# Normalised input, top-k attention and local windowed transformer branches, joined residually

A Trainium2 kernel in raw Bass, and a series of changes to it. Each change is traced through the code, then its result is given.

`front` normalises the tokens and projects queries, keys and values, and `topk_attention` then handles 32 (batch, head) groups of eight query tiles each. It is software-pipelined in periods. In period n PE computes the scores of group n+2 and turns the probabilities of group n-1, ACT evacuates scores, counts signs and takes exponentials, DVE searches the threshold of group n+1 and finishes group n, and Pool masks queries and copies value heads. Scores live in SBUF in two group slots `S[:, g]`, PSUM is split by bank between scores, transposes and context, and rows that the search cannot settle are flagged for `repair`. `local_transformer` runs the second branch and `join` adds both to the input. Ordering between engines inside a block is by hand-written semaphores; on DVE, `Steps` counts an engine's own instructions so that a dependent one can wait for its producer.

## The inputs

The reference program's inputs, by name, type and shape:

~~~text
L0_attn_x: float32 [2, 1024, 128]
L0_attn_qkv_w: float32 [384, 128]
L0_attn_qkv_b: float32 [384]
L0_attn_out_w: float32 [128, 128]
L0_attn_out_b: float32 [128]
L0_ffn_Wqkv: float32 [6, 128, 3072]
L0_ffn_q_scale: float32 [6, 64]
L0_ffn_k_scale: float32 [6, 64]
L0_ffn_Wo: float32 [6, 1024, 128]
L0_ffn_ln_g: float32 [6, 128]
L0_ffn_ln_b: float32 [6, 128]
L0_ffn_W1: float32 [6, 128, 682]
L0_ffn_b1: float32 [6, 682]
L0_ffn_W2: float32 [6, 341, 128]
L0_ffn_b2: float32 [6, 128]
~~~

## The kernel

This version passes the check below. Parts that the changes do not touch are left out, as marked.

~~~python
from contextlib import ExitStack
import concourse.bass as bass
from concourse import mybir
F32 = mybir.dt.float32
BF16 = mybir.dt.bfloat16
I32 = mybir.dt.int32
ALU = mybir.AluOpType
ACT = mybir.ActivationFunctionType
AX = mybir.AxisListType
ds = bass.ds
SKIP_A = False
FORCE = []
SKIP_B = False
P = 128
BANK = 512
EPS = 1e-5
B, T = 2, 1024
TOK = B * T
TILES = TOK // P
HEADS, HD = 16, 8
K_TOP = int(0.7 * T)
FILL = -10000.0
GROUPS = B * HEADS
QT = T // P
HALF = QT // 2
KBLK = T // P
UNITS = GROUPS * QT
SC = 2.0 ** -40
EXP_SCALE = HD ** -0.5 / SC
Z = -0.5221
DENSITY = 0.3481
WINDOW = 8
SQRT_BITS = float(0x1fbd1df5)
NEXT_UP = 2.0 ** -24 * 1.0001
class Steps:
    def __init__(self, eng, sem, base=0):
        self.eng, self.sem, self.base, self.n = eng, sem, base, 0
    def did(self, ins):
        self.n += 1
        ins.then_inc(self.sem, 1)
    def wait(self):
        self.eng.wait_ge(self.sem, self.base + self.n)
def front(nc, ctx, A, M):
    sb = lambda n, s, d=F32: ctx.enter_context(nc.sbuf_tensor(n, s, d))
    sem = lambda n: ctx.enter_context(nc.semaphore(n))
    ps = M["ps"]
    with ExitStack() as own:
        osb = lambda n, s, d=F32: own.enter_context(nc.sbuf_tensor(n, s, d))
# ... lines 49 to 71 left out
        G = TOK // BANK
# ... lines 73 to 76 left out
            def _(sp):
                loads = [(x0, A["x_t"]), (w, A["a_w"]), (bq, A["a_bq"]), (bk, A["a_bk"]), (bv, A["a_bv"]),
                         (M["hmask"], A["c_hmask"]), (M["ident"], A["c_ident"]), (M["iota8"], A["c_iota8"])]
                for t, a in loads:
                    sp.dma_start(t[:], a).then_inc(s_ld, 16)
                for name in ("pt_out", "pv_done", "ctx_out"):
                    sp.sem_inc(M[name], 2)
                sp.wait_ge(s_ld, 16 * len(loads))
                sp.nop().then_inc(s_end, 1)
            @block.vector
            def _(dve):
                nc.vector.memset(M["mean_w"][:], 1.0 / P).then_inc(s_set, 1)
                nc.vector.memset(M["eps"][:], EPS).then_inc(s_set, 1)
                nc.vector.memset(M["xa"][:], 0.0).then_inc(s_set, 1)
                nc.vector.memset(M["vh"][:], 1.0).then_inc(s_set, 1)
                nc.vector.memset(M["flags"][:], 0.0).then_inc(s_set, 1)
                dve.wait_ge(s_end, 1)
                nc.vector.tensor_scalar(bqs[:], bq[:], SC, None, ALU.mult).then_inc(s_set, 1)
                for g in range(G):
                    dve.wait_ge(s_mean, g + 1)
                    nc.vector.tensor_tensor(col(xc, g), col(x0, g), bank(g), ALU.subtract).then_inc(s_xc, 1)
                for g in range(G):
                    dve.wait_ge(s_sd, g + 1)
                    nc.vector.reciprocal(col(sq, g), col(sq, g)).then_inc(s_rs, 1)
                    dve.wait_ge(s_rs, g + 1)
                    nc.vector.tensor_tensor(col(xn, g), col(xc, g), col(sq, g), ALU.mult).then_inc(s_xn, 1)
                for g in range(G):
                    dve.wait_ge(s_v, 4 * g + 4)
                    nc.vector.tensor_tensor(
                        M["v"][:, 4 * g:4 * g + 4, :], bank(g).rearrange("p (t f) -> p t f", t=4),
                        bv[:].unsqueeze(1).to_broadcast([P, 4, P]), ALU.add).then_inc(s_ve, 1)
            @block.tensor
            def _(pe):
                pe.wait_ge(s_end, 1)
                pe.wait_ge(s_set, 1)
                for g in range(G):
                    nc.tensor.matmul(bank(g), M["mean_w"][:], col(x0, g), start=True, stop=True).then_inc(s_mean, 1)
                for g in range(G):
                    pe.wait_ge(s_sq, g + 1)
                    nc.tensor.matmul(bank(4 + g), M["mean_w"][:], col(sq, g), start=True, stop=True).then_inc(s_var, 1)
                for g in range(G):
                    pe.wait_ge(s_xn, g + 1)
                    nc.tensor.matmul(bank(g), w[:, 0:P], col(xn, g), start=True, stop=True).then_inc(s_qk, 1)
                    nc.tensor.matmul(bank(4 + g), w[:, P:2 * P], col(xn, g), start=True, stop=True).then_inc(s_qk, 1)
                for t in range(TILES):
                    if t % 4 == 0:
                        pe.wait_ge(s_qke, 2 * (t // 4) + 2)
                    nc.tensor.matmul(ps[:, P * t:P * (t + 1)], xn[:, P * t:P * (t + 1)], w[:, 2 * P:3 * P],
                                     start=True, stop=True).then_inc(s_v, 1)
            @block.scalar
            def _(act):
                act.wait_ge(s_set, 6)
                for g in range(G):
                    act.wait_ge(s_xc, g + 1)
                    nc.scalar.activation(col(sq, g), col(xc, g), ACT.Square).then_inc(s_sq, 1)
                for g in range(G):
                    act.wait_ge(s_var, g + 1)
                    nc.scalar.activation(col(sq, g), bank(4 + g), ACT.Sqrt, bias=M["eps"][:]).then_inc(s_sd, 1)
                for g in range(G):
                    act.wait_ge(s_qk, 2 * g + 2)
                    nc.scalar.activation(col(M["q_t"], g), bank(g), ACT.Identity, bias=bqs[:], scale=SC).then_inc(s_qke, 1)
                    nc.scalar.activation(col(M["k_t"], g), bank(4 + g), ACT.Identity, bias=bk[:]).then_inc(s_qke, 1)
            @block.gpsimd
            def _(pool):
                for g in range(G):
                    pool.wait_ge(s_xn, g + 1)
                    if g == 0:
                        pool.wait_ge(s_set, 3)
                    b, at = g * BANK // T, g * BANK % T
                    nc.gpsimd.tensor_copy(M["xa"][:, b, 1 + at:1 + at + BANK], col(xn, g))
def topk_attention(nc, ctx, M):
    ps = M["ps"]
    sem = lambda n: ctx.enter_context(nc.semaphore(n))
# ... lines 150 to 152 left out
    s_ev = sem("scores_in_sbuf")
    s_nt = sem("threshold_ready")
    s_ct = sem("count_ready")
    s_mx = sem("exp_bias_ready")
# ... lines 157 to 161 left out
    s_pt = sem("probs_t_ready")
    s_h = sem("dve_head_steps")
    s_t = sem("dve_tail_steps")
    s_c = sem("dve_context_steps")
    s_pe, s_pv, s_cx = (M[n] for n in ("pt_out", "pv_done", "ctx_out"))
    with ExitStack() as own:
        sb = lambda n, s, d=F32: own.enter_context(nc.sbuf_tensor(n, s, d))
        S = sb("scores", [P, 2, QT, T])
        E = sb("exps", [P, QT, T])
        U = sb("signed", [P, 4, T])
        Y = sb("pushed", [P, 2, T])
        PT = sb("probs_t", [P, 2, KBLK, P])
# ... lines 174 to 176 left out
        st = lambda n: sb(n, [P, 2, QT])
        tot, cnt, mx, nb = (st(n) for n in ("row_sum", "count", "row_max", "exp_bias"))
        pt = sb("points", [P, 2, 4, 2, QT])
        step, diff, diff2 = (sb(n, [P, 2, QT]) for n in ("step", "diff", "diff_far"))
        sig, tmp = sb("sigma", [P, QT]), sb("tmp", [P, QT])
        cross = sb("crossed", [P, 2, QT], I32)
        side, sgn, x, nud, idx, idx2 = (st(n) for n in ("side", "sgn", "signed_thr", "nudged", "idx", "idx_next"))
        thr, num, kth, nxt, bad, tmp2 = (st(n) for n in ("thr", "exact_num", "kth", "next_value", "bad", "off"))
        bn = sb("bn", [P, 2, QT, 6])
        top8 = sb("top8", [P, QT, 8])
        hit = sb("hit", [P, QT, 8])
        pick = sb("pick", [P, QT, 8])
        rden = sb("rden", [P, QT])
        def within(n):
            return not isinstance(n, int) or 0 <= n < GROUPS
        def scores(pe, n, g):
            b = n // HEADS
            pe.wait_ge(s_qm, n + 1)
            for j in range(QT):
                if not (isinstance(n, int) and 8 * n + j < 2):
                    pe.wait_ge(s_ev, QT * n + j - 1)
                for h in range(2):
                    mm = nc.tensor.matmul(ps[:, BANK * (2 * (j % 2) + h):BANK * (2 * (j % 2) + h + 1)],
                                          qm[:, g, P * j:P * (j + 1)],
                                          M["k_t"][:, ds(b * T + BANK * h, BANK)], start=True, stop=True)
                mm.then_inc(s_sc, 1)
        def probs_t(pe, n, j):
            pe.wait_ge(s_p, QT * n + j + 1)
            for h in range(2):
                pe.wait_ge(s_pe, 2 * QT * n + 2 * j + h + 1)
                for c in range(4):
                    mm = nc.tensor.transpose(ps[:, BANK * (4 + h) + P * c:BANK * (4 + h) + P * (c + 1)],
                                             E[:, j, P * (4 * h + c):P * (4 * h + c + 1)], M["ident"][:])
                mm.then_inc(s_pt, 1)
        def pv(pe, n, g, j):
            if j == 0:
                pe.wait_ge(s_vh, n + 1)
            if j == 0:
                pe.wait_ge(s_cx, n + 2)
            pe.wait_ge(s_pe, 2 * QT * n + 2 * j + 4)
            o = BANK * (6 + j // HALF) + 16 * (j % HALF)
            for c in range(KBLK):
                mm = nc.tensor.matmul(ps[:, o:o + HD + 1], PT[:, j % 2, c, :], M["vh"][:, g, c, :],
                                      start=(c == 0), stop=(c == KBLK - 1))
            mm.then_inc(s_pv, 1)
        def pe_tail(pe, n, g):
            probs_t(pe, n, 0)
            for j in range(QT):
                if j + 1 < QT:
                    probs_t(pe, n, j + 1)
                pv(pe, n, g, j)
        def evacuate(act, n, g):
            for j in range(QT):
                if not (isinstance(n, int) and n < 2):
                    act.wait_ge(s_p, QT * n - 2 * QT + j + 1)
                act.wait_ge(s_sc, QT * n + j + 1)
                nc.scalar.activation(S[:, g, j, :], ps[:, 2 * BANK * (j % 2):2 * BANK * (j % 2 + 1)], ACT.Identity,
                                     accum_out=tot[:, g, j:j + 1]).then_inc(s_ev, 1)
        def count(act, n, g, k, tiles):
            if tiles[0] == 0:
                act.wait_ge(s_nt, 4 * n + k + 1)
                if not (isinstance(n, int) and n + k == 0):
                    act.wait_ge(s_ct, 3 * n + k)
            for j in tiles:
                ins = nc.scalar.activation(junk_a[:, j, :], S[:, g, j, :], ACT.Sign, bias=pt[:, g, k, 0, j:j + 1],
                                           accum_out=cnt[:, g, j:j + 1])
            if tiles[-1] == QT - 1:
                ins.then_inc(s_ct, 1)
        def exps(act, n, g, j):
            act.wait_ge(s_mx, n + 1)
            nc.scalar.activation(E[:, j, :], S[:, g, j, :], ACT.Exp, bias=nb[:, g, j:j + 1],
                                 scale=EXP_SCALE).then_inc(s_ex, 1)
        def evacuate_t(act, n, j):
            act.wait_ge(s_pv, QT * n + j + 1)
            for h in range(2):
                act.wait_ge(s_pt, 2 * QT * n + 2 * j + h + 1)
                nc.scalar.activation(PT[:, j % 2, 4 * h:4 * h + 4, :], ps[:, BANK * (4 + h):BANK * (5 + h)],
                                     ACT.Identity).then_inc(s_pe, 1)
        def signed(act, n, g, tiles):
            for j in tiles:
                act.wait_ge(s_sg, n + 1)
                if not (isinstance(n, int) and n == 0 and j < 4):
                    act.wait_ge(s_yp, QT * n + j - 3)
                nc.scalar.activation(U[:, j % 4, :], S[:, g, j, :], ACT.Identity, scale=sgn[:, g, j:j + 1]).then_inc(s_u, 1)
        SIGN = 3
        BESIDE = (((0, 3),), ((0, 3),), ((0, 2), (SIGN, 2)), ((SIGN, 2), (1, 1)), ((1, 3), (SIGN, 2)),
                  ((1, 3), (SIGN, 2), (1, 1)), ((2, 3),), ((2, 5),))
        def act_period(act, n, g):
            done = [0, 0, 0, 0]
            for j in range(QT):
                if within(n - 1):
                    evacuate_t(act, n - 1, j)
                if within(n):
                    exps(act, n, g, j)
                for k, m in BESIDE[j]:
                    tiles = range(done[k], done[k] + m)
                    if k == SIGN and within(n):
                        signed(act, n, g, tiles)
                    if k != SIGN and within(n + 1):
                        count(act, n + 1, 1 - g, k, tiles)
                    done[k] += m
            if within(n + 2):
                evacuate(act, n + 2, g)
        V = nc.vector
        def first_threshold(dve, own_, n, g):
            for j in range(QT):
                dve.wait_ge(s_ev, QT * n + j + 1)
                ins = V.bn_stats(bn[:, g, j, :], S[:, g, j, 0:P])
            own_.did(ins)
            own_.wait()
            own_.did(V.tensor_tensor(sig[:], bn[:, g, :, 2], bn[:, g, :, 5], ALU.add))
            own_.wait()
            own_.did(V.tensor_scalar(sig[:].bitcast(I32), sig[:].bitcast(I32), 0.5,
                                     SQRT_BITS - 3.5 * 2 ** 23, ALU.mult, ALU.add))
            own_.wait()
            own_.did(V.tensor_scalar(tmp[:], sig[:], -Z, None, ALU.mult))
            own_.did(V.tensor_scalar(step[:, 0, :], sig[:], 1.0 / (2 * T * DENSITY), None, ALU.mult))
            own_.did(V.memset(step[:, 1, :], 1.0))
            own_.wait()
            V.scalar_tensor_tensor(out=pt[:, g, 0, 0, :], in0=tot[:, g, :], scalar=-1.0 / T, in1=tmp[:],
                                   op0=ALU.mult, op1=ALU.add).then_inc(s_nt, 1)
        def next_threshold(dve, own_, n, g, k):
            new, old = pt[:, g, k], pt[:, g, max(k - 1, 0)]
            dve.wait_ge(s_ct, 3 * n + k + 1)
# ... lines 301 to 317 left out
            own_.did(V.reciprocal(tmp[:], step[:, 1, :]))
            own_.wait()
            own_.did(V.tensor_tensor(tmp[:], tmp[:], step[:, 0, :], ALU.mult))
            own_.wait()
            own_.did(V.tensor_tensor(tmp[:], tmp[:], pt[:, g, k, 1, :], ALU.mult))
            own_.wait()
            V.tensor_tensor(pt[:, g, k + 1, 0, :], pt[:, g, k, 0, :], tmp[:], ALU.subtract).then_inc(s_nt, 1)
        def row_max(dve, own_, n, g):
            for j in range(QT):
                ins = V.tensor_reduce(mx[:, g, j:j + 1], S[:, g, j, :], AX.X, ALU.max)
            own_.did(ins)
            own_.wait()
            V.tensor_scalar(nb[:, g, :], mx[:, g, :], -EXP_SCALE, None, ALU.mult).then_inc(s_mx, 1)
        def exact_count(dve, own_, n, g):
            c = slice(0, QT)
            own_.did(V.tensor_scalar(thr[:, g, c], pt[:, g, 3, 0, c], -1.0, None, ALU.mult))
            own_.wait()
            for j in range(QT):
                ins = V.tensor_scalar(junk_d[:, j, :], S[:, g, j, :], thr[:, g, j:j + 1], None, ALU.is_ge, ALU.add,
                                      accum_out=num[:, g, j:j + 1])
            own_.did(ins)
            own_.wait()
            own_.did(V.tensor_scalar(side[:, g, c], num[:, g, c], K_TOP - 0.5, None, ALU.is_ge))
            own_.wait()
            V.tensor_scalar(sgn[:, g, c], side[:, g, c], -2.0, 1.0, ALU.mult, ALU.add).then_inc(s_sg, 1)
            dve.wait_ge(s_sg, n + 1)
            own_.did(V.tensor_tensor(x[:, g, c], sgn[:, g, c], thr[:, g, c], ALU.mult))
            own_.did(V.scalar_tensor_tensor(out=idx[:, g, c], in0=num[:, g, c], scalar=K_TOP - 0.5, in1=sgn[:, g, c],
                                            op0=ALU.subtract, op1=ALU.mult))
            own_.wait()
            own_.did(V.scalar_tensor_tensor(out=nud[:, g, c], in0=x[:, g, c], scalar=-1.0, in1=x[:, g, c],
# ... lines 349 to 376 left out
        def hits(g, at):
            return V.tensor_tensor(hit[:], M["iota8"][:].unsqueeze(1).to_broadcast([P, QT, 8]),
                                   at[:, g, :].unsqueeze(2).to_broadcast([P, QT, 8]), ALU.is_equal)
        def select(dve, own_, n, g):
            own_.did(hits(g, idx))
            own_.wait()
# ... lines 383 to 388 left out
        def flag_step(own_, n, g, step):
            bad_if = lambda value, bound, op: V.scalar_tensor_tensor(
                out=bad[:, g, :], in0=value[:, g, :], scalar=bound, in1=bad[:, g, :], op0=op, op1=ALU.add)
            if step == 0:
                own_.did(hits(g, idx2))
                own_.did(V.tensor_scalar(bad[:, g, :], tot[:, g, :], -(2.0 ** -2), None, ALU.is_lt))
            elif step == 1:
                own_.did(V.tensor_tensor(pick[:], hit[:], top8[:], ALU.mult))
                own_.did(V.tensor_tensor(tmp2[:, g, :], idx[:, g, :], side[:, g, :], ALU.subtract))
            elif step == 2:
                own_.did(V.tensor_reduce(nxt[:, g, :], pick[:], AX.X, ALU.add))
                own_.did(bad_if(tmp2, WINDOW - 1.5, ALU.is_gt))
            elif step == 3:
                own_.did(V.tensor_tensor(nxt[:, g, :], kth[:, g, :], nxt[:, g, :], ALU.is_equal))
                own_.did(bad_if(mx, 2.0 ** -13, ALU.is_gt))
            elif step == 4:
                own_.did(bad_if(nxt, 0.5, ALU.is_gt))
            elif step == 5:
                own_.did(bad_if(mx, 0.9 * FILL / EXP_SCALE, ALU.is_lt))
            elif step == 6:
                own_.did(V.scalar_tensor_tensor(out=M["flags"][:, ds(QT * n, QT)], in0=x[:, g, :],
                                                scalar=0.0, in1=bad[:, g, :], op0=ALU.is_equal, op1=ALU.add))
# ... lines 411 to 416 left out
                own_.wait()
        def context(dve, own_, n):
            b, h = n // HEADS, n % HEADS
            dve.wait_ge(s_pv, 2 + QT * n + QT)
            out = ps[:, BANK * 6:BANK * 8].rearrange("p (x c) -> p x c", x=2)[:, :, 0:16 * HALF]
            out = out.rearrange("p x (j e) -> p x j e", e=16)
            den = rden[:].rearrange("p (x j) -> p x j", x=2)
            own_.did(V.tensor_scalar(den, out[:, :, :, HD], 1e-30, None, ALU.max))
            own_.wait()
            own_.did(V.reciprocal(rden[:], rden[:]))
            own_.wait()
            for xy in range(2):
                ins = V.tensor_tensor(M["ctx"][:, ds(b * QT + HALF * xy, HALF), ds(h * HD, HD)], out[:, xy, :, 0:HD],
                                      den[:, xy, :].unsqueeze(2).to_broadcast([P, HALF, HD]), ALU.mult)
            ins.then_inc(s_cx, 1)
        HEAD_STEPS = 6 + 4 + 8 + 10 + 1
        TAIL_STEPS = 10 + QT + 4 + 11
        def dve_period(dve, n, g):
            head = Steps(dve, s_h, HEAD_STEPS * (n + 1)) if within(n + 1) else None
            tail = Steps(dve, s_t, TAIL_STEPS * n) if within(n) else None
            late = Steps(dve, s_c, 2 * (n - 1)) if within(n - 1) else None
            H = lambda f, *a: f(dve, head, n + 1, 1 - g, *a) if head else None
            L = lambda f, *a: f(dve, tail, n, g, *a) if tail else None
            H(first_threshold)
            L(exact_count)
            L(near_values, 0)
            H(next_threshold, 0)
            L(near_values, 1)
            L(near_values, 2)
            L(near_values, 3)
            H(next_threshold, 1)
            L(select)
            L(probs)
            if late:
                context(dve, late, n - 1)
            H(next_threshold, 2)
            H(row_max)
            assert head is None or head.n == HEAD_STEPS, head.n
            assert tail is None or tail.n == TAIL_STEPS, tail.n
        with nc.Block() as block:
            @block.gpsimd
            def _(pool):
                def q_masked(n, g):
                    if not isinstance(n, int) or n > 1:
                        pool.wait_ge(s_sc, QT * n - QT)
                    nc.gpsimd.tensor_tensor(qm[:, g, :], M["q_t"][:, ds((n // HEADS) * T, T)],
                                            M["hmask"][:, ds(n % HEADS, 1)].to_broadcast([P, T]),
                                            ALU.mult).then_inc(s_qm, 1)
                def v_head(n, g):
                    if not isinstance(n, int) or n > 1:
                        pool.wait_ge(s_pv, QT * n - QT + 2)
                    nc.gpsimd.tensor_copy(M["vh"][:, g, :, 0:HD],
# ... lines 469 to 473 left out
                v_head(1, 1)
                with pool.Fori(1, GROUPS // 2 - 1) as i:
                    q_masked(2 * i + 1, 1)
                    v_head(2 * i, 0)
                    q_masked(2 * i + 2, 0)
                    v_head(2 * i + 1, 1)
                q_masked(GROUPS - 1, 1)
                v_head(GROUPS - 2, 0)
                v_head(GROUPS - 1, 1)
            def periods(Fori, period):
                for n in range(-2, 2):
                    period(n, n % 2)
                with Fori(0, GROUPS // 2 - 2) as i:
                    period(2 * i + 2, 0)
                    period(2 * i + 3, 1)
                for n in range(GROUPS - 2, GROUPS + 1):
                    period(n, n % 2)
            @block.tensor
            def _(pe):
                def period(n, g):
                    if within(n - 1):
                        pe_tail(pe, n - 1, 1 - g)
                    if within(n + 2):
                        scores(pe, n + 2, g)
                periods(pe.Fori, period)
            @block.scalar
            def _(act):
                periods(act.Fori, lambda n, g: act_period(act, n, g))
            @block.vector
            def _(dve):
                periods(dve.Fori, lambda n, g: dve_period(dve, n, g))
def repair(nc, M):
    ps = M["ps"]
    V = nc.vector
    DROP = T - K_TOP
    ROUNDS, AT = DROP // 8, DROP % 8
    FILL_SC = FILL / EXP_SCALE
    with ExitStack() as own:
        sb = lambda n, s, d=F32: own.enter_context(nc.sbuf_tensor(n, s, d))
        sem = lambda n: own.enter_context(nc.semaphore(n))
# ... lines 514 to 517 left out
        S, W, X, E = (sb(n, [P, T]) for n in ("r_scores", "r_left", "r_sparse", "r_exps"))
# ... lines 519 to 533 left out
        DVE_STEPS = 2 + 2 * ROUNDS + 12
        def units(eng, work):
            eng.wait_ge(s_m, 8)
            some = eng.value_load(marked[0:1, 0:1], min_val=0, max_val=1)
            with eng.If(some > 0):
                with eng.Fori(0, UNITS) as u:
                    mark = eng.value_load(marks[0:1, ds(u, 1)], min_val=0, max_val=1)
                    with eng.If(mark > 0):
# ... lines 542 to 548 left out
        with nc.Block() as block:
            @block.gpsimd
            def _(pool):
                nc.gpsimd.memset(vr[:], 1.0).then_inc(s_m, 1)
                nc.gpsimd.memset(ones[:], 1.0).then_inc(s_m, 1)
                pool.sem_inc(s_done, 1)
                def work(u, k):
                    n, j = u // QT, u % QT
                    b, h = n // HEADS, n % HEADS
                    pool.wait_ge(s_done, k + 1)
                    nc.gpsimd.tensor_tensor(qr[:], M["q_t"][:, ds(b * T + j * P, P)],
                                            M["hmask"][:, ds(h, 1)].to_broadcast([P, P]), ALU.mult).then_inc(s_op, 1)
                    nc.gpsimd.tensor_copy(vr[:, :, 0:HD], M["v"][:, ds(b * QT, QT), ds(h * HD, HD)]).then_inc(s_op, 1)
                units(pool, work)
# ... lines 563 to 585 left out
            def _(act):
                def work(u, k):
                    act.wait_ge(s_x, k + 1)
                    nc.scalar.activation(E[:], X[:], ACT.Exp, bias=nb[:], scale=EXP_SCALE).then_inc(s_e, 1)
                    act.wait_ge(s_t, k + 1)
                    nc.scalar.activation(pt[:], ps[:, 2 * BANK:4 * BANK], ACT.Identity).then_inc(s_te, 1)
                units(act, work)
            @block.sync
            def _(sp):
                sp.wait_ge(s_m, 8)
            @block.vector
            def _(dve):
# ... lines 598 to 606 left out
                def work(u, k):
                    n, j = u // QT, u % QT
                    b, h = n // HEADS, n % HEADS
                    st = Steps(dve, s_d, DVE_STEPS * k)
                    def ready():
                        st.wait()
# ... lines 613 to 617 left out
                    ready()
                    with dve.Fori(0, ROUNDS) as i:
                        dve.wait_ge(s_d, DVE_STEPS * k + 2 * i + 2)
                        dve.sem_inc(M["passed"], 1)
# ... lines 622 to 654 left out
                    V.tensor_scalar(M["ctx"][:, ds(b * QT + j, 1), ds(h * HD, HD)].rearrange("p a e -> p (a e)"),
                                    out[:, 0:HD], rden[:], None, ALU.mult).then_inc(s_done, 1)
                    assert st.n == DVE_STEPS, st.n
                units(dve, work)
DEPTH = 6
BH, BD = 16, 64
INNER = BH * BD
WIN = 32
PAIRS = BH // 2
DI = int(P * 4 * 2 / 3)
CH = [(0, P), (P, P), (2 * P, DI - 2 * P)]
QK_SCALE = 8.0
MASKED = -1e30
G = TOK // BANK
RSQRT_BITS = float(0x5f3759df)
QK = 2 * INNER
def local_transformer(nc, ctx, A, M):
    ps = M["ps"]
    sem = lambda n: ctx.enter_context(nc.semaphore(n))
    xa, xb = M["xa"], M["xb"]
    V = nc.vector
    with ExitStack() as own:
        sb = lambda n, s, d=F32: own.enter_context(nc.sbuf_tensor(n, s, d))
# ... lines 678 to 747 left out
        s_ge = sem("b_gelu")
        s_h = sem("b_hidden")
        s_o = sem("b_mlp_out")
        s_fo = sem("b_layer_done")
        tile_at = lambda t: (t // QT, (t % QT) * P)
        ring = lambda i: ps[:, BANK * (4 + i % 2):BANK * (5 + i % 2)]
        CREDIT = 12
        V_, CT_, PT_, TQ_, TK_ = "v", "ctx turned", "probs turned", "q turned", "k turned"
        USES = [(V_, 0), (V_, 1), (TQ_, 0), (TK_, 0)]
        for n_ in range(TILES + 1):
            in_period = ((CT_, n_ - 1), (V_, n_ + 2), (PT_, n_), (TQ_, n_ + 1), (TK_, n_ + 1))
            USES += [(what, t) for what, t in in_period if 0 <= t < TILES]
        PLACE = {use: 2 * i for i, use in enumerate(USES)}
        FILLS = {use: 2 * i for i, use in enumerate(u for u in USES if u[0] != V_)}
        def steady(table, step, what, t):
            return table[what, t] if isinstance(t, int) else table[what, 5] + step * (t - 5)
        def emptied(l, what, t, i):
            return 160 * l + steady(PLACE, 10, what, t) + i + 1 + CREDIT
        def filled(l, what, t, i):
            return 8 * TILES * l + steady(FILLS, 8, what, t) + i + 1 + 2
        def layers(eng, section):
            with eng.Fori(0, DEPTH) as l:
                section(l)
        def periods(eng, l, prologue, period, epilogue):
            prologue(l)
            period(l, 0, 0)
            period(l, 1, 1)
            with eng.Fori(0, TILES // 2 - 2) as i:
                period(l, 2 * i + 2, 0)
                period(l, 2 * i + 3, 1)
            period(l, TILES - 2, 0)
            period(l, TILES - 1, 1)
            epilogue(l)
        cols = lambda t, g: t[:, BANK * g:BANK * (g + 1)]
        EARLY = range(G - 1)
        LATE = G - 1
        norm_bank = lambda g: cols(ps, g if g < LATE else 4)
        def within(t):
            return not isinstance(t, int) or 0 <= t < TILES
        with nc.Block() as block:
            @block.sync
            def _(sp):
                sp.dma_start(rot[:], A["b_rot"]).then_inc(s_fix, 16)
                sp.dma_start(mask[:], A["b_mask"]).then_inc(s_fix, 16)
                for s, k in ((s_v, 4), (s_qn, 2), (s_c, CREDIT), (s_yo, 1), (s_co, 1), (s_fo, G), (s_s, 2),
                             (s_f, 2), (s_pv, 2), (s_h, 3), (s_ge, 3), (s_o, 2), (s_e, 1),
                             (s_v2[0], 256), (s_v2[1], 256)):
                    sp.sem_inc(s, k)
# ... lines 796 to 800 left out
                def weights_mlp(l):
                    for t, a in ((w1, "b_w1"), (w2, "b_w2"), (b1, "b_b1"), (vecs, "b_vecs")):
                        src = A[a][ds(l, 1)]
                        src = src.rearrange("l p c n -> (l p) c n") if a == "b_w2" else src.rearrange("l p n -> (l p) n")
                        sp.dma_start(t[:], src).then_inc(s_wf, 16)
                def v_windows(l, t1, p):
# ... lines 807 to 810 left out
                    for par in range(2):
                        for w in range(4):
                            lo = 64 * par
                            src = vt[WIN * w:WIN * (w + 1), p, par, :]
                            old = vt[WIN * (w - 1):WIN * w, p, par, :] if w else vt[3 * WIN:, 1 - p, par, :]
                            sp.dma_start(v2[lo + WIN:lo + 2 * WIN, p, w, :], src).then_inc(s_v2[p], 16)
                            sp.dma_start(v2[lo:lo + WIN, p, w, :], old).then_inc(s_v2[p], 16)
# ... lines 818 to 821 left out
                def prologue(l):
                    v_windows(l, 0, 0)
                    v_windows(l, 1, 1)
                def period(l, t, p):
                    if within(t + 2):
                        v_windows(l, t + 2, p)
                def section(l):
                    periods(sp, l, prologue, period, lambda l: None)
                    sp.sem_inc(M["passed"], 1)
                    nxt = (l + 1) % DEPTH
# ... lines 832 to 848 left out
            def _(pool):
# ... lines 850 to 854 left out
                def cosines(l, t1):
                    n = TILES * l + t1
                    for i in range(2):
                        pool.wait_ge(s_qn, 2 * n + i + 3)
                        if i == 0:
                            if not (isinstance(t1, int) and t1 == 0):
                                pool.wait_ge(s_r, 2 * n)
                        nc.gpsimd.tensor_tensor(
                            rc[:, BH * i:BH * (i + 1), :], qk[:, BH * i:BH * (i + 1), :],
                            rot_l[:, 2 * i, ds(t1 % QT, 1), :].to_broadcast([P, BH, BD]), ALU.mult).then_inc(s_cos, 1)
                def prologue(l):
                    cosines(l, 0)
                    cosines(l, 1)
                def period(l, t, p):
                    if within(t + 2):
                        cosines(l, t + 2)
                def section(l):
# ... lines 872 to 876 left out
                    pool.wait_ge(s_rot, 4 * (l + 1))
                    periods(pool, l, prologue, period, lambda l: None)
                    pool.wait_ge(s_wf, 64 * (l + 1))
                    for g in range(G):
# ... lines 881 to 888 left out
            def _(pe):
                def free(l, what, t, i):
                    pe.wait_ge(s_c, emptied(l, what, t, i) - 2)
                def project(l, t1, p1, between=lambda i: None):
                    n = TILES * l + t1
# ... lines 894 to 918 left out
                def windows(left, right, heads=range(BH)):
# ... lines 920 to 925 left out
                    return mm
                def scores(l, t, p):
                    n = TILES * l + t
                    pe.wait_ge(s_halo, n + 1)
                    pe.wait_ge(s_co, n + 1)
                    pe.wait_ge(s_c, emptied(l, TK_, t, 1))
                    pe.sem_inc(M["passed"], 1)
                    windows(lambda half, c, w: q_t[half, c, WIN * w:WIN * (w + 1)],
                            lambda half, c, w: k_t[half, p, c, WIN * w:WIN * (w + 2)]).then_inc(s_s, 1)
# ... lines 935 to 947 left out
                def turn_ctx(l, t, halves=(0, 1)):
                    pe.wait_ge(s_co, TILES * l + t + 2)
                    turn(l, t, CT_, lambda c: cn[:, c, :, :], halves)
                def project_out(l, t, last):
                    pe.wait_ge(s_c, emptied(l, CT_, t, 1))
                    pe.wait_ge(s_c, emptied(l, *last, 0))
                    for c in range(PAIRS):
                        mm = nc.tensor.matmul(ring(0)[:, 0:P], w_o[:, c, :], ct[:, c, :],
# ... lines 956 to 963 left out
                def prologue(l):
# ... lines 965 to 967 left out
                    turn_k(l, 0)
                def period(l, t, p):
                    scores(l, t, p)
                    def ctx_half(i):
# ... lines 972 to 1015 left out
                def up(l, g):
                    pe.wait_ge(s_xn, G * l + g + 1)
                    for c, (o, m) in enumerate(CH):
                        pe.wait_ge(s_ge, 3 * (G * l + g) + c + 1)
                        nc.tensor.matmul(ps[0:m, BANK * (1 + c):BANK * (2 + c)], w1[:, DI + o:DI + o + m], cols(xs, g),
                                         start=True, stop=True).then_inc(s_g, 1)
                        pe.wait_ge(s_h, 3 * (G * l + g) + c + 1)
                        nc.tensor.matmul(ps[0:m, BANK * (5 + c):BANK * (6 + c)], w1[:, o:o + m], cols(xs, g),
                                         start=True, stop=True).then_inc(s_a, 1)
                def down(l, g):
                    pe.wait_ge(s_fo, G + G * l + g)
                    for c, (o, m) in enumerate(CH):
                        pe.wait_ge(s_h, 3 + 3 * (G * l + g) + c + 1)
                        mm = nc.tensor.matmul(ps[:, 0:BANK], w2[0:m, c, :], hid[0:m, g % 2, c, :],
                                              start=(c == 0), stop=(c == 2))
# ... lines 1031 to 1033 left out
            def _(act):
# ... lines 1035 to 1055 left out
                def v_out(l, t, p, halves=(0, 1)):
# ... lines 1057 to 1059 left out
                    for i in halves:
                        act.wait_ge(s_v, 4 + 2 * n + i + 1)
                        out_of_ring(i, vt[:, p, i, :])
                def turned_out(l, t, what, dst, halves=(0, 1)):
                    for i in halves:
                        act.wait_ge(s_f, filled(l, what, t, i))
                        out_of_ring(i, dst(slice(4 * i, 4 * i + 4)))
                def exps(l, t):
                    act.wait_ge(s_sub, TILES * l + t + 1)
                    nc.scalar.activation(pe_[:].rearrange("p (c r) e -> p r c e", r=2),
# ... lines 1070 to 1074 left out
                def prologue(l):
# ... lines 1076 to 1081 left out
                    qk_out(l, 0, 0)
                def period(l, t, p):
                    if within(t + 1):
                        halo(l, t + 1, 1 - p)
# ... lines 1086 to 1132 left out
                def gelus(l, g):
                    for c, (o, m) in enumerate(CH):
                        act.wait_ge(s_g, 3 * (G * l + g) + c + 1)
                        act.wait_ge(s_h, 3 * (G * l + g) + c + 1)
                        nc.scalar.activation(gel[0:m, c, :], ps[0:m, BANK * (1 + c):BANK * (2 + c)], ACT.Gelu,
                                             bias=b1[0:m, 3 + c:4 + c]).then_inc(s_ge, 1)
# ... lines 1139 to 1141 left out
            def _(dve):
                N_STEPS, S_STEPS = 13 + 4, 3
                def normed(l, t1):
# ... lines 1145 to 1154 left out
                    for _ in range(3):
# ... lines 1156 to 1160 left out
                        st.wait()
                    dve.wait_ge(s_cos, 2 * n) if not (isinstance(t1, int) and t1 == 0) else None
                    for i in range(2):
                        V.tensor_tensor(qk[:, BH * i:BH * (i + 1), :],
# ... lines 1165 to 1207 left out
                def context(l, t):
                    n = TILES * l + t
                    dve.wait_ge(s_2, S_STEPS * (n + 1))
                    dve.wait_ge(s_pv, 2 + n + 1)
                    for r in range(2):
                        ins = V.tensor_tensor(
                            cn[:, :, r, :], ps[:, BANK * (6 + r):BANK * (7 + r)].rearrange("p (c e) -> p c e", e=BD),
                            rsum[:].rearrange("p (c r) -> p r c", r=2)[:, r, :].unsqueeze(2).to_broadcast([P, PAIRS, BD]),
                            ALU.mult)
                    ins.then_inc(s_co, 1)
# ... lines 1218 to 1223 left out
                def prologue(l):
                    for t in range(2):
                        normed(l, t)
                        rotated(l, t)
                def period(l, t, p):
                    softmax(l, t)
                    row_sums(l, t)
                    if within(t + 2):
                        normed(l, t + 2)
                    elif t == TILES - 2:
                        for g in EARLY:
                            centred(l, g)
                    else:
                        rstd(l, 0)
                    context(l, t)
                    if within(t - 1):
                        added(l, t - 1)
                    if within(t + 2):
                        rotated(l, t + 2)
# ... lines 1243 to 1266 left out
                def hidden(l, g):
                    dve.wait_ge(s_o, G * l + g + 1)
                    for c, (o, m) in enumerate(CH):
                        dve.wait_ge(s_ge, 3 + 3 * (G * l + g) + c + 1)
                        dve.wait_ge(s_a, 3 * (G * l + g) + c + 1)
                        V.scalar_tensor_tensor(out=hid[0:m, g % 2, c, :], in0=ps[0:m, BANK * (5 + c):BANK * (6 + c)],
                                               scalar=b1[0:m, c:c + 1], in1=gel[0:m, c, :],
                                               op0=ALU.add, op1=ALU.mult).then_inc(s_h, 1)
                def mlp_added(l, g):
                    b, at = g * BANK // T, g * BANK % T
# ... lines 1277 to 1281 left out
def join(nc, A, M, out):
    ps = M["ps"]
    V = nc.vector
    with ExitStack() as own:
        sb = lambda n, s: own.enter_context(nc.sbuf_tensor(n, s, F32))
        sem = lambda n: own.enter_context(nc.semaphore(n))
# ... lines 1288 to 1294 left out
            def _(sp):
                for t, a in ((x0, "x_t"), (w, "a_wo"), (bias, "a_bo")):
                    sp.dma_start(t[:], A[a]).then_inc(s_ld, 16)
                for g in range(G):
                    sp.wait_ge(s_1, 3 * g + 3)
                    sp.dma_start(out[:, BANK * g:BANK * (g + 1)], col(y, g)).then_inc(s_out, 16)
                sp.wait_ge(s_out, 16 * G)
            @block.tensor
            def _(pe):
                for g in range(G):
                    for t in range(4 * g, 4 * g + 4):
                        mm = nc.tensor.transpose(ps[:, P * t:P * (t + 1)], M["ctx"][:, t, :], M["ident"][:])
                    mm.then_inc(s_t, 1)
                pe.wait_ge(s_ld, 48)
                for g in range(G):
                    pe.wait_ge(s_te, g + 1)
                    nc.tensor.matmul(ps[:, BANK * (4 + g):BANK * (5 + g)], w[:], col(ct, g), start=True, stop=True).then_inc(s_y, 1)
            @block.scalar
            def _(act):
                for g in range(G):
                    act.wait_ge(s_t, g + 1)
                    nc.scalar.activation(col(ct, g), col(ps, g), ACT.Identity).then_inc(s_te, 1)
            @block.vector
            def _(dve):
                dve.wait_ge(s_ld, 48)
                for g in range(G):
                    b, at = g * BANK // T, g * BANK % T
                    dve.wait_ge(s_y, g + 1)
                    V.tensor_scalar(col(y, g), ps[:, BANK * (4 + g):BANK * (5 + g)], bias[:], None, ALU.add).then_inc(s_1, 1)
                    dve.wait_ge(s_1, 3 * g + 1)
                    V.tensor_tensor(col(y, g), col(y, g), col(x0, g), ALU.add).then_inc(s_1, 1)
                    dve.wait_ge(s_1, 3 * g + 2)
                    V.tensor_tensor(col(y, g), col(y, g), M["xa"][:, b, 1 + at:1 + at + BANK], ALU.add).then_inc(s_1, 1)
def build(nc, A, out):
    with ExitStack() as ctx:
        sb = lambda n, s, d=F32: ctx.enter_context(nc.sbuf_tensor(n, s, d))
        M = {
            "ps": ctx.enter_context(nc.psum_tensor("ps", [P, 8 * BANK], F32)),
# ... lines 1333 to 1335 left out
        M["passed"] = ctx.enter_context(nc.semaphore("waits_passed"))
        with ExitStack() as own:
            sa = lambda n, s, d=F32: own.enter_context(nc.sbuf_tensor(n, s, d))
# ... lines 1339 to 1343 left out
            for name in ("pt_out", "pv_done", "ctx_out"):
                M[name] = own.enter_context(nc.semaphore(name))
            front(nc, own, A, M)
            if not SKIP_A:
                topk_attention(nc, own, M)
                if FORCE:
                    with nc.semaphore("zz") as zz, nc.Block() as block:
                        @block.vector
                        def _(dve):
                            for f in FORCE:
                                nc.vector.memset(M["flags"][:, f:f + 1], 1.0).then_inc(zz, 1)
                            dve.wait_ge(zz, len(FORCE))
                repair(nc, M)
            else:
                with nc.semaphore("zz") as zz, nc.Block() as block:
                    @block.vector
                    def _(dve):
                        nc.vector.memset(M["ctx"][:], 0.0).then_inc(zz, 1)
                        dve.wait_ge(zz, 1)
# ... lines 1363 to 1416 left out
def kernel(**inputs):
# ... lines 1418 to 1422 left out
    A = {k: nc.dram_tensor(k, a.shape, F32, kind="ExternalInput").ap() for k, a in arrays.items()}
    out = nc.dram_tensor("out_t", (P, TOK), F32, kind="ExternalOutput").ap()
# ... lines 1425 to 1428 left out
~~~

## The check

Each version is built for the chip and then run in the instruction-level simulator with its race detector on. The run must end, and the outputs must be finite and agree with the reference within bounds. A version can fail by a data race (a PSUM bank conflict among them), a semaphore race, a deadlock, NaN or inf, wrong values, a read of memory that it has not written, or a refusal by the build. The simulator fills memory that was never written with NaN and refuses most reads of bytes that still belong to an earlier tile.

## Change 1, to the kernel above

~~~diff
--- before.py
+++ after.py
@@ -225,8 +225,8 @@
                 if j + 1 < QT:
                     probs_t(pe, n, j + 1)
                 pv(pe, n, g, j)
-        def evacuate(act, n, g):
-            for j in range(QT):
+        def evacuate(act, n, g, tiles):
+            for j in tiles:
                 if not (isinstance(n, int) and n < 2):
                     act.wait_ge(s_p, QT * n - 2 * QT + j + 1)
                 act.wait_ge(s_sc, QT * n + j + 1)
@@ -260,7 +260,7 @@
                 nc.scalar.activation(U[:, j % 4, :], S[:, g, j, :], ACT.Identity, scale=sgn[:, g, j:j + 1]).then_inc(s_u, 1)
         SIGN = 3
         BESIDE = (((0, 3),), ((0, 3),), ((0, 2), (SIGN, 2)), ((SIGN, 2), (1, 1)), ((1, 3), (SIGN, 2)),
-                  ((1, 3), (SIGN, 2), (1, 1)), ((2, 3),), ((2, 5),))
+                  ((1, 2), (SIGN, 2)), ((1, 2),), ())
         def act_period(act, n, g):
             done = [0, 0, 0, 0]
             for j in range(QT):
@@ -275,8 +275,11 @@
                     if k != SIGN and within(n + 1):
                         count(act, n + 1, 1 - g, k, tiles)
                     done[k] += m
-            if within(n + 2):
-                evacuate(act, n + 2, g)
+            for j in range(QT):
+                if within(n + 2):
+                    evacuate(act, n + 2, g, (j,))
+                if within(n + 1):
+                    count(act, n + 1, 1 - g, 2, (j,))
         V = nc.vector
         def first_threshold(dve, own_, n, g):
             for j in range(QT):
@@ -330,6 +333,7 @@
             V.tensor_scalar(nb[:, g, :], mx[:, g, :], -EXP_SCALE, None, ALU.mult).then_inc(s_mx, 1)
         def exact_count(dve, own_, n, g):
             c = slice(0, QT)
+            dve.wait_ge(s_nt, 4 * n + 4)
             own_.did(V.tensor_scalar(thr[:, g, c], pt[:, g, 3, 0, c], -1.0, None, ALU.mult))
             own_.wait()
             for j in range(QT):
@@ -429,15 +433,18 @@
                 ins = V.tensor_tensor(M["ctx"][:, ds(b * QT + HALF * xy, HALF), ds(h * HD, HD)], out[:, xy, :, 0:HD],
                                       den[:, xy, :].unsqueeze(2).to_broadcast([P, HALF, HD]), ALU.mult)
             ins.then_inc(s_cx, 1)
-        HEAD_STEPS = 6 + 4 + 8 + 10 + 1
+        FIRST_STEPS = 6
+        HEAD_STEPS = FIRST_STEPS + 4 + 8 + 10 + 1
         TAIL_STEPS = 10 + QT + 4 + 11
         def dve_period(dve, n, g):
             head = Steps(dve, s_h, HEAD_STEPS * (n + 1)) if within(n + 1) else None
+            following = Steps(dve, s_h, HEAD_STEPS * (n + 2)) if within(n + 2) else None
             tail = Steps(dve, s_t, TAIL_STEPS * n) if within(n) else None
             late = Steps(dve, s_c, 2 * (n - 1)) if within(n - 1) else None
             H = lambda f, *a: f(dve, head, n + 1, 1 - g, *a) if head else None
             L = lambda f, *a: f(dve, tail, n, g, *a) if tail else None
-            H(first_threshold)
+            if head:
+                head.n = FIRST_STEPS
             L(exact_count)
             L(near_values, 0)
             H(next_threshold, 0)
@@ -449,8 +456,11 @@
             L(probs)
             if late:
                 context(dve, late, n - 1)
+            H(row_max)
             H(next_threshold, 2)
-            H(row_max)
+            if following:
+                first_threshold(dve, following, n + 2, g)
+                assert following.n == FIRST_STEPS
             assert head is None or head.n == HEAD_STEPS, head.n
             assert tail is None or tail.n == TAIL_STEPS, tail.n
         with nc.Block() as block:
~~~

This change interleaves evacuation of the next scores with the third `count` pass, moves `first_threshold` one period earlier, places `row_max` before the last `next_threshold`, and adds an `s_nt` wait in `exact_count`. Two things are to be checked: whether `s_h` increments match the bases of `head` and `following`, and whether the ACT and DVE waits on `s_nt`, `s_p`, `s_ev` and `s_ct` form no cycle.

`first_threshold` calls `own_.did` six times, which is `FIRST_STEPS`. In period n `following` has base 29(n+2), while `head` has base 29(n+1) and starts at 6. The other 23 steps of `head` (4, 8 and 10 in `next_threshold`, 1 in `row_max`) precede `following`, and the assert holds `head.n` at 29. So `s_h` stands at 29(n+2) when `following` begins, and both bases match.

On ACT, passes 0 and 1 of group n+1, eight tiles each, come before the new loop. In it `evacuate` waits for `s_p` of group n and `count` for `s_nt` 4(n+1)+3 from `next_threshold` 1; DVE does both ahead of `H(next_threshold, 2)`. That call wants `s_ct` 3(n+1)+3, and `first_threshold` wants `s_ev` up to 8(n+2)+8, both raised by this loop. No wait points back, so there is no cycle.

`exact_count` reads `pt[:, g, 3, 0, c]`, whose writer raises only `s_nt`. Each group makes four increments, so `dve.wait_ge(s_nt, 4 * n + 4)` orders the read, even for group 31, where no `first_threshold` lies between.

Verdict: it passes the check.

Result: the version passed the check.

## Change 2, on top of change 1

~~~diff
--- before.py
+++ after.py
@@ -443,8 +443,7 @@
             late = Steps(dve, s_c, 2 * (n - 1)) if within(n - 1) else None
             H = lambda f, *a: f(dve, head, n + 1, 1 - g, *a) if head else None
             L = lambda f, *a: f(dve, tail, n, g, *a) if tail else None
-            if head:
-                head.n = FIRST_STEPS
+            H(first_threshold)
             L(exact_count)
             L(near_values, 0)
             H(next_threshold, 0)
~~~

This change replaces the assignment of `FIRST_STEPS` to `head.n` with a call of `first_threshold` at the start of each DVE period, and leaves the call at the end in place. Two things are to be checked: whether `s_nt` rises exactly four times per group, as `count` and `exact_count` assume, and whether `s_h` rises exactly `HEAD_STEPS` times per group, as the `Steps` bases assume.

`first_threshold` ends in `.then_inc(s_nt, 1)`, and it now runs twice per group: as `following` at the end of one period and through `H(first_threshold)` at the start of the next. With three `next_threshold` calls that is five increments of `s_nt` per group, where `count` and `exact_count` reckon with four.

For `s_h`, period -2 runs `following` for group 0 on base 0 and leaves the semaphore at 6. In period -1 `head` also has base 0 and `n` 0. Its `bn_stats` instructions write `bn[:, 0, j, :]` again, and its first `own_.wait()` asks for `s_h` of 1, which the earlier call has already supplied. The `tensor_tensor` reading `bn[:, g, :, 2]` is therefore ordered behind none of the new writes; the Trainium skill's VectorE page says that consecutive Vector instructions do not make such a read safe.

This data race on `bn` precedes the surplus `s_nt` increment, which comes from that same call's last instruction. For group 0 the rewritten statistics are equal, but group 1's base of 29 is already passed by an `s_h` of 35, so its fresh values are unprotected too.

Verdict: it fails with a data race.

Result: the version failed with a data race.

~~~text
RaceCondition: Single-core race (core 0)
READ(bn) without proper synchronization with prior op WRITE(bn) which is DVE instruction #37, but this READ is only synchronized with DVE instructions through #35.
Prior Instruction I-2684 : DVE BNStats wait:S[scores_in_sbuf]>=1 out=[dt.float32@bn_set:[[96, 128], [1, 6]]] in=[dt.float32@scores_set:[[16384, 128], [1, 128]]] 
Current Instruction I-2700 : DVE TensorTensor wait:S[dve_head_steps]>=1 out=[dt.float32@sigma_set:[[8, 128], [1, 8]]] in=[dt.float32@bn_set+2:[[96, 128], [6, 8]], dt.float32@bn_set+5:[[96, 128], [6, 8]]] op=AluOpType.add  update:S[dve_head_steps]++1
~~~

## Change 3, on top of change 1

~~~diff
--- before.py
+++ after.py
@@ -259,8 +259,7 @@
                     act.wait_ge(s_yp, QT * n + j - 3)
                 nc.scalar.activation(U[:, j % 4, :], S[:, g, j, :], ACT.Identity, scale=sgn[:, g, j:j + 1]).then_inc(s_u, 1)
         SIGN = 3
-        BESIDE = (((0, 3),), ((0, 3),), ((0, 2), (SIGN, 2)), ((SIGN, 2), (1, 1)), ((1, 3), (SIGN, 2)),
-                  ((1, 2), (SIGN, 2)), ((1, 2),), ())
+        BESIDE = (((0, 4),), ((0, 3),), ((0, 1), (SIGN, 4)), ((SIGN, 2), (1, 2)), ((SIGN, 2), (1, 3)), ((1, 3),), (), ())
         def act_period(act, n, g):
             done = [0, 0, 0, 0]
             for j in range(QT):
@@ -446,13 +445,13 @@
             if head:
                 head.n = FIRST_STEPS
             L(exact_count)
+            H(next_threshold, 0)
             L(near_values, 0)
-            H(next_threshold, 0)
             L(near_values, 1)
             L(near_values, 2)
             L(near_values, 3)
+            L(select)
             H(next_threshold, 1)
-            L(select)
             L(probs)
             if late:
                 context(dve, late, n - 1)
~~~

This change redistributes the counting and signing tiles in `BESIDE`, and moves `next_threshold` 0 ahead of `near_values` 0 and `next_threshold` 1 behind `select`. Two things are to be checked: whether every `s_nt` and `s_ct` wait between `count` and `next_threshold` can be met in the new order, and whether `signed` can obtain `s_yp` for each slot of `U` it reuses.

In period n pass 0 of group n+1 takes 4, 3 and 1 tiles in the first three `BESIDE` entries, and pass 1 takes 2, 3 and 3; pass 2 stays in the loop behind, so `s_ct` rises three times. Pass 0 ends ahead of `(SIGN, 4)`, so `next_threshold` 0 gets `s_ct` 3(n+1)+1 without help from `near_values`. Its `s_nt` 4(n+1)+2 admits pass 1 in the fourth entry. Pass 1 ends in the sixth, which gives `next_threshold` 1 its 3(n+1)+2 behind `select`, and the resulting `s_nt` 4(n+1)+3 admits pass 2. Each of these waits is for work placed ahead on the other engine.

`signed` waits for `s_yp` of 8n+j-3. Tiles 0 to 3 ask for at most 8n, which belongs to the previous group, whose `near_values` calls DVE made one period earlier. Tiles 4 to 7 ask for 8n+1 to 8n+4, the pushes of tiles 0 to 3, and those were signed in the third entry. DVE reaches `near_values` straight after `next_threshold` 0, before it asks for pass 1. Each slot `U[:, j % 4]` is free when rewritten.

Verdict: it passes the check.

Result: the version passed the check.

## Change 4, on top of change 1

~~~diff
--- before.py
+++ after.py
@@ -189,10 +189,10 @@
         rden = sb("rden", [P, QT])
         def within(n):
             return not isinstance(n, int) or 0 <= n < GROUPS
-        def scores(pe, n, g):
+        def scores(pe, n, g, tiles):
             b = n // HEADS
             pe.wait_ge(s_qm, n + 1)
-            for j in range(QT):
+            for j in tiles:
                 if not (isinstance(n, int) and 8 * n + j < 2):
                     pe.wait_ge(s_ev, QT * n + j - 1)
                 for h in range(2):
@@ -219,12 +219,23 @@
                 mm = nc.tensor.matmul(ps[:, o:o + HD + 1], PT[:, j % 2, c, :], M["vh"][:, g, c, :],
                                       start=(c == 0), stop=(c == KBLK - 1))
             mm.then_inc(s_pv, 1)
-        def pe_tail(pe, n, g):
-            probs_t(pe, n, 0)
-            for j in range(QT):
-                if j + 1 < QT:
-                    probs_t(pe, n, j + 1)
-                pv(pe, n, g, j)
+        def turn_ahead(pe, n, g, tiles):
+            for j in tiles:
+                if j < QT:
+                    probs_t(pe, n, j)
+                if j > 0:
+                    pv(pe, n, g, j - 1)
+        AHEAD = 2
+        def pe_period(pe, n, g):
+            if within(n + 2):
+                scores(pe, n + 2, g, range(0, 2))
+            if within(n - 1):
+                turn_ahead(pe, n - 1, 1 - g, range(AHEAD, QT + 1))
+            for j, last in ((0, 5), (1, QT)):
+                if within(n + 2):
+                    scores(pe, n + 2, g, range(2 + 3 * j, last))
+                if within(n):
+                    turn_ahead(pe, n, g, (j,))
         def evacuate(act, n, g, tiles):
             for j in tiles:
                 if not (isinstance(n, int) and n < 2):
@@ -260,7 +271,7 @@
                 nc.scalar.activation(U[:, j % 4, :], S[:, g, j, :], ACT.Identity, scale=sgn[:, g, j:j + 1]).then_inc(s_u, 1)
         SIGN = 3
         BESIDE = (((0, 3),), ((0, 3),), ((0, 2), (SIGN, 2)), ((SIGN, 2), (1, 1)), ((1, 3), (SIGN, 2)),
-                  ((1, 2), (SIGN, 2)), ((1, 2),), ())
+                  ((1, 3), (SIGN, 2), (1, 1)), ((2, 3),), ((2, 5),))
         def act_period(act, n, g):
             done = [0, 0, 0, 0]
             for j in range(QT):
@@ -280,6 +291,8 @@
                     evacuate(act, n + 2, g, (j,))
                 if within(n + 1):
                     count(act, n + 1, 1 - g, 2, (j,))
+                if within(n) and j in (4, QT - 1):
+                    evacuate_t(act, n, 0 if j == 4 else 1)
         V = nc.vector
         def first_threshold(dve, own_, n, g):
             for j in range(QT):
@@ -446,13 +459,13 @@
             if head:
                 head.n = FIRST_STEPS
             L(exact_count)
+            H(next_threshold, 0)
             L(near_values, 0)
-            H(next_threshold, 0)
             L(near_values, 1)
             L(near_values, 2)
             L(near_values, 3)
+            L(select)
             H(next_threshold, 1)
-            L(select)
             L(probs)
             if late:
                 context(dve, late, n - 1)
@@ -500,12 +513,7 @@
                     period(n, n % 2)
             @block.tensor
             def _(pe):
-                def period(n, g):
-                    if within(n - 1):
-                        pe_tail(pe, n - 1, 1 - g)
-                    if within(n + 2):
-                        scores(pe, n + 2, g)
-                periods(pe.Fori, period)
+                periods(pe.Fori, lambda n, g: pe_period(pe, n, g))
             @block.scalar
             def _(act):
                 periods(act.Fori, lambda n, g: act_period(act, n, g))
~~~

This change starts a group's first transposes on PE one period earlier, adds matching `evacuate_t` calls on ACT, changes `BESIDE`, and reorders `next_threshold` calls on DVE. Two things are to be checked: whether `evacuate_t` handles each tile exactly once, so that `s_pe` matches its waits, and whether `count` raises `s_ct` exactly three times per group.

On PE `turn_ahead` transposes tiles 0 and 1 of a group in its own period and the rest in the next, each tile once. On ACT the main loop still calls `evacuate_t(act, n - 1, j)` for all eight `j`, and the new line adds tiles 0 and 1 of group n. That is ten calls and 20 increments of `s_pe` per group, against the 16 that `probs_t` and `pv` count. Tiles 0 and 1 are handled twice, first repeated for group 0 in period 1.

`BESIDE` regains `(2, 3)` and `(2, 5)`, eight tiles of pass 2, while the later loop still calls `count(act, n + 1, 1 - g, 2, (j,))` for each tile. `s_ct` thus rises four times per group. In period -1 the first copy for group 0 starts on `s_ct` of 2, writes `junk_a[:, 0, :]` and ends by raising `s_ct` to 3. The second copy's tile 0 again waits on `s_ct` for 2, so nothing orders its write to `junk_a[:, 0, :]` behind the first.

This data race comes two periods before the repeated `evacuate_t`. The two writes carry equal values, yet the surplus `s_ct` would release group 1's `next_threshold` 0 uncounted.

Verdict: it fails with a data race.

Result: the version failed with a data race.

~~~text
RaceCondition: Single-core race (core 0)
WRITE(junk_act) without proper synchronization with prior op WRITE(junk_act) which is Activation instruction #41, but this WRITE is only synchronized with Activation instructions through #40.
Prior Instruction I-1684 : ACT Activation wait:S[count_ready]>=2 out=[dt.bfloat16@junk_act_set:[[8192, 128], [1, 1024]], dt.float32@count_set:[[16, 128], [1, 1]]] in=[dt.float32@scores_set:[[16384, 128], [1, 1024]], dt.float32@points_set+32:[[128, 128], [1, 1]], 1, 0] func=ActivationFunctionType.Sign 
Current Instruction I-1696 : ACT Activation wait:S[count_ready]>=2 out=[dt.bfloat16@junk_act_set:[[8192, 128], [1, 1024]], dt.float32@count_set:[[16, 128], [1, 1]]] in=[dt.float32@scores_set:[[16384, 128], [1, 1024]], dt.float32@points_set+32:[[128, 128], [1, 1]], 1, 0] func=ActivationFunctionType.Sign 
~~~

## Change 5, on top of change 3

~~~diff
--- before.py
+++ after.py
@@ -189,10 +189,10 @@
         rden = sb("rden", [P, QT])
         def within(n):
             return not isinstance(n, int) or 0 <= n < GROUPS
-        def scores(pe, n, g):
+        def scores(pe, n, g, tiles):
             b = n // HEADS
             pe.wait_ge(s_qm, n + 1)
-            for j in range(QT):
+            for j in tiles:
                 if not (isinstance(n, int) and 8 * n + j < 2):
                     pe.wait_ge(s_ev, QT * n + j - 1)
                 for h in range(2):
@@ -450,8 +450,8 @@
             L(near_values, 1)
             L(near_values, 2)
             L(near_values, 3)
+            H(next_threshold, 1)
             L(select)
-            H(next_threshold, 1)
             L(probs)
             if late:
                 context(dve, late, n - 1)
@@ -500,10 +500,12 @@
             @block.tensor
             def _(pe):
                 def period(n, g):
+                    if within(n + 2):
+                        scores(pe, n + 2, g, range(0, 2))
                     if within(n - 1):
                         pe_tail(pe, n - 1, 1 - g)
                     if within(n + 2):
-                        scores(pe, n + 2, g)
+                        scores(pe, n + 2, g, range(2, QT))
                 periods(pe.Fori, period)
             @block.scalar
             def _(act):
~~~

This change issues the first two score tiles of a group on PE before `pe_tail`, and puts `next_threshold` 1 back ahead of `select` on DVE. Two things are to be checked: whether the `s_qm` and `s_ev` waits in `scores` can be met before `pe_tail` runs, and whether the second `count` pass can raise `s_ct` before `select` and `probs` run.

In period n the early call covers tiles 0 and 1 of group n+2. `s_qm` must reach n+3. Pool's `q_masked` for that group needs `s_sc` of 8(n+1), given by scores PE issued up to period n-2, and the `v_head` of group n just before it needs `s_pv` 8n-6, given by `pv` calls up to period n-1. `s_ev` must reach 8(n+2)-1 and 8(n+2), which are tiles 6 and 7 of group n+1, evacuated in ACT's period n-1. None of this needs the coming `pe_tail`. The scores use PSUM banks 0 to 3 and `pe_tail` banks 4 to 7, so moving them ahead touches no shared bank.

`next_threshold` 1 waits for `s_ct` 3(n+1)+2, raised by pass 1 in the sixth `BESIDE` entry. Up to there ACT waits on `next_threshold` 0, `exact_count`, `near_values`, the previous period's `first_threshold` and `row_max`, and PE's `pe_tail`. DVE places the first three ahead of `next_threshold` 1, and of DVE `pe_tail` needs `s_p` of group n-1 and `s_cx` of group n-2, both from the previous period. The first ACT wait on `probs` of group n is in `evacuate`, behind pass 1. Both waits can be met.

Verdict: it passes the check.

Result: the version passed the check.

## Change 6, on top of change 3

~~~diff
--- before.py
+++ after.py
@@ -189,10 +189,10 @@
         rden = sb("rden", [P, QT])
         def within(n):
             return not isinstance(n, int) or 0 <= n < GROUPS
-        def scores(pe, n, g):
+        def scores(pe, n, g, tiles):
             b = n // HEADS
             pe.wait_ge(s_qm, n + 1)
-            for j in range(QT):
+            for j in tiles:
                 if not (isinstance(n, int) and 8 * n + j < 2):
                     pe.wait_ge(s_ev, QT * n + j - 1)
                 for h in range(2):
@@ -219,12 +219,23 @@
                 mm = nc.tensor.matmul(ps[:, o:o + HD + 1], PT[:, j % 2, c, :], M["vh"][:, g, c, :],
                                       start=(c == 0), stop=(c == KBLK - 1))
             mm.then_inc(s_pv, 1)
-        def pe_tail(pe, n, g):
-            probs_t(pe, n, 0)
-            for j in range(QT):
-                if j + 1 < QT:
-                    probs_t(pe, n, j + 1)
-                pv(pe, n, g, j)
+        def turn_ahead(pe, n, g, tiles):
+            for j in tiles:
+                if j < QT:
+                    probs_t(pe, n, j)
+                if j > 0:
+                    pv(pe, n, g, j - 1)
+        AHEAD = 2
+        def pe_period(pe, n, g):
+            if within(n + 2):
+                scores(pe, n + 2, g, range(0, 2))
+            if within(n - 1):
+                turn_ahead(pe, n - 1, 1 - g, range(AHEAD, QT + 1))
+            for j, last in ((0, 5), (1, QT)):
+                if within(n + 2):
+                    scores(pe, n + 2, g, range(2 + 3 * j, last))
+                if within(n):
+                    turn_ahead(pe, n, g, (j,))
         def evacuate(act, n, g, tiles):
             for j in tiles:
                 if not (isinstance(n, int) and n < 2):
@@ -258,27 +269,31 @@
                 if not (isinstance(n, int) and n == 0 and j < 4):
                     act.wait_ge(s_yp, QT * n + j - 3)
                 nc.scalar.activation(U[:, j % 4, :], S[:, g, j, :], ACT.Identity, scale=sgn[:, g, j:j + 1]).then_inc(s_u, 1)
-        SIGN = 3
-        BESIDE = (((0, 4),), ((0, 3),), ((0, 1), (SIGN, 4)), ((SIGN, 2), (1, 2)), ((SIGN, 2), (1, 3)), ((1, 3),), (), ())
+        ONE, TWO, TILE, SIGN = range(4)
+        PLAN = ((TILE, 3), (ONE, 4), (TILE, 1), (ONE, 4), (SIGN, 4), (TILE, 1), (TWO, 2), (SIGN, 2), (TILE, 1),
+                (TWO, 1), (SIGN, 2), (TILE, 1), (TWO, 5), (TILE, 1))
         def act_period(act, n, g):
-            done = [0, 0, 0, 0]
-            for j in range(QT):
-                if within(n - 1):
-                    evacuate_t(act, n - 1, j)
-                if within(n):
-                    exps(act, n, g, j)
-                for k, m in BESIDE[j]:
-                    tiles = range(done[k], done[k] + m)
-                    if k == SIGN and within(n):
-                        signed(act, n, g, tiles)
-                    if k != SIGN and within(n + 1):
-                        count(act, n + 1, 1 - g, k, tiles)
-                    done[k] += m
+            done = [0] * 4
+            for what, m in PLAN:
+                tiles = range(done[what], done[what] + m)
+                done[what] += m
+                if what in (ONE, TWO) and within(n + 1):
+                    count(act, n + 1, 1 - g, what, tiles)
+                elif what == SIGN and within(n):
+                    signed(act, n, g, tiles)
+                elif what == TILE:
+                    for j in tiles:
+                        if within(n - 1) and j >= AHEAD:
+                            evacuate_t(act, n - 1, j)
+                        if within(n):
+                            exps(act, n, g, j)
             for j in range(QT):
                 if within(n + 2):
                     evacuate(act, n + 2, g, (j,))
                 if within(n + 1):
                     count(act, n + 1, 1 - g, 2, (j,))
+                if within(n) and j in (4, QT - 1):
+                    evacuate_t(act, n, 0 if j == 4 else 1)
         V = nc.vector
         def first_threshold(dve, own_, n, g):
             for j in range(QT):
@@ -442,11 +457,10 @@
             late = Steps(dve, s_c, 2 * (n - 1)) if within(n - 1) else None
             H = lambda f, *a: f(dve, head, n + 1, 1 - g, *a) if head else None
             L = lambda f, *a: f(dve, tail, n, g, *a) if tail else None
-            if head:
-                head.n = FIRST_STEPS
+            H(first_threshold)
             L(exact_count)
+            L(near_values, 0)
             H(next_threshold, 0)
-            L(near_values, 0)
             L(near_values, 1)
             L(near_values, 2)
             L(near_values, 3)
@@ -499,12 +513,7 @@
                     period(n, n % 2)
             @block.tensor
             def _(pe):
-                def period(n, g):
-                    if within(n - 1):
-                        pe_tail(pe, n - 1, 1 - g)
-                    if within(n + 2):
-                        scores(pe, n + 2, g)
-                periods(pe.Fori, period)
+                periods(pe.Fori, lambda n, g: pe_period(pe, n, g))
             @block.scalar
             def _(act):
                 periods(act.Fori, lambda n, g: act_period(act, n, g))
~~~

This change replaces `BESIDE` with `PLAN` on ACT, turns two tiles ahead on PE through `pe_period`, and calls `first_threshold` at the start of each DVE period, with a reordered `next_threshold` 0. Two things are to be checked: whether `s_nt` and `s_h` rise per group exactly as their waits assume, and whether `turn_ahead` and `evacuate_t` treat each tile once, in one order.

The version it starts from runs `first_threshold` with `following` at the end of each period, and that call remains; `H(first_threshold)` adds a second one per group. `s_nt` rises five times per group instead of four, and `s_h` 35 times instead of 29. Period -2 leaves `s_h` at 6 for group 0. In period -1 `head` restarts at base 0 with `n` 0, its `bn_stats` instructions write `bn[:, 0, j, :]` afresh, and its first `own_.wait()` asks for 1. The 6 satisfies that at once, so the `tensor_tensor` that reads `bn[:, g, :, 2]` and `bn[:, g, :, 5]` has no wait behind the new writes. That is a data race on `bn`.

The surplus `s_nt` increment is made by the last instruction of the same call, so this read is met first. For group 0 the statistics are equal, but group 1 starts from base 29 with `s_h` at 35 and loses real ordering.

The turning is consistent. `PLAN` sums to eight tiles for each kind; PE's `probs_t` and ACT's `evacuate_t` both take tiles 0 and 1 of group n in period n and tiles 2 to 7 in period n+1, once and in order.

Verdict: it fails with a data race.

Result: the version failed with a data race.

~~~text
RaceCondition: Single-core race (core 0)
READ(bn) without proper synchronization with prior op WRITE(bn) which is DVE instruction #37, but this READ is only synchronized with DVE instructions through #35.
Prior Instruction I-2698 : DVE BNStats wait:S[scores_in_sbuf]>=1 out=[dt.float32@bn_set:[[96, 128], [1, 6]]] in=[dt.float32@scores_set:[[16384, 128], [1, 128]]] 
Current Instruction I-2714 : DVE TensorTensor wait:S[dve_head_steps]>=1 out=[dt.float32@sigma_set:[[8, 128], [1, 8]]] in=[dt.float32@bn_set+2:[[96, 128], [6, 8]], dt.float32@bn_set+5:[[96, 128], [6, 8]]] op=AluOpType.add  update:S[dve_head_steps]++1
~~~
